# A change to a kernel

A Trainium2 kernel in Tile for eight cores. Each change is traced through the code before it is run; then its result is given, and at the end why.

## The inputs

From the reference program:

~~~python
kernel_name = 'mk_decoder_preln_d1_seqx_r4_e17f54'
~~~

The reference program's inputs, by name, type and shape, before any split over the cores:

~~~text
x: bfloat16 [4, 512, 512]
ctx_2048: bfloat16 [4, 512, 512]
L0_attn_wq: bfloat16 [512, 2048]
L0_attn_wk: bfloat16 [512, 512]
L0_attn_wv: bfloat16 [512, 512]
L0_attn_wo: bfloat16 [2048, 512]
L0_ffn_Wg: bfloat16 [512, 8]
L0_ffn_W1: bfloat16 [8, 512, 704]
L0_ffn_W3: bfloat16 [8, 512, 704]
L0_ffn_W2: bfloat16 [8, 704, 512]
L0_ffn_sw1: bfloat16 [512, 704]
L0_ffn_sw3: bfloat16 [512, 704]
L0_ffn_sw2: bfloat16 [704, 512]
~~~

## The kernel

This version passes the check below.

~~~python
import numpy as np
import ml_dtypes
import concourse.bass as bass
from concourse import mybir
from concourse.masks import make_identity
from concourse.replica_groups import get_cc_xor_peer_info
from concourse.libnrt import logical_to_physical_core_id, get_dma_mask_from_physical, CoreAddress
F32 = mybir.dt.float32
BF = mybir.dt.bfloat16
I32 = mybir.dt.int32
U32 = mybir.dt.uint32
AF = mybir.ActivationFunctionType
ALU = mybir.AluOpType
AX = mybir.AxisListType
POOL = mybir.EngineType.Pool
SPLIT = 2.0 ** 20
SUBN = 1.5 * 2.0 ** 14
GRP = [list(range(8))]
PAIR = [[0, 1], [2, 3], [4, 5], [6, 7]]
MT = [128, 128, 128, 128, 96, 96]
MO = [0, 128, 256, 384, 512, 608]
def input_shard_spec():
    b = ("core_a", "core_b")
    a = ("core_a", "core_b", "hbm")
    return {
        "x": (b, None, None),
        "ctx_2048": (b, None, None),
        "L0_attn_wq": (None, "hbm"),
        "L0_attn_wk": (None, "hbm"),
        "L0_attn_wv": (None, "hbm"),
        "L0_attn_wo": ("hbm", None),
        "L0_ffn_W1": (a, None, None),
        "L0_ffn_W3": (a, None, None),
        "L0_ffn_W2": (a, None, None),
    }
def _rope_table():
    pos = np.arange(512, dtype=np.float32)
    fr = (10000.0 ** (-np.arange(0, 64, 2, dtype=np.float32) / 64)).astype(np.float32)
    th = np.outer(fr, pos).astype(np.float32)
    cs = np.stack([np.cos(th), np.sin(th)], 1)
    return np.tile(cs, (4, 1, 1)).astype(ml_dtypes.bfloat16)
class _InOrder:
    def __init__(self, tc, eng):
        self.tc, self.eng, self.on = tc, eng, False
    def __getattr__(self, name):
        fn = getattr(self.eng, name)
        def call(*a, **k):
            ins = fn(*a, **k)
            return self.tc.keep_in_program_order(ins) if self.on else ins
        return call
def kernel(tc, ins, outs):
    nc = tc.nc
    G, SP = nc.gpsimd, nc.sync
    T, S, V = _InOrder(tc, nc.tensor), _InOrder(tc, nc.scalar), _InOrder(tc, nc.vector)
    pid = nc.partition_id(engines=[mybir.EngineType.DVE])
    par = pid % 2
    with (
        tc.sbuf_pool(name="cst", bufs=1) as cst,
        tc.sbuf_pool(name="big", bufs=1) as big,
        tc.sbuf_pool(name="wrk", bufs=2) as wrk,
        tc.sbuf_pool(name="sml", bufs=4) as sml,
        tc.psum_pool(name="psA", bufs=2) as psA,
        tc.psum_pool(name="psB", bufs=2) as psB,
        tc.psum_pool(name="psC", bufs=2) as psC,
        tc.tile_pool(name="drm", bufs=1, space=bass.MemoryType.DRAM) as drm,
    ):
        xt = big.tile([128, 4, 512], BF, name="xt")
        xsrc = ins["x"][0].rearrange("(n p) d -> p n d", p=128)
        for t in range(4):
            SP.dma_start(out=xt[:, t], in_=xsrc[:, t])
        wk = big.tile([128, 4, 256], BF, name="wk")
        SP.dma_start(out=wk[:], in_=ins["L0_attn_wk"].rearrange("(n p) d -> p n d", p=128))
        cs = cst.tile([128, 2, 512], BF, name="cs")
        SP.dma_start(out=cs[:], in_=nc.inline_tensor(_rope_table(), name="ropetab")[:])
        wq = big.tile([128, 4, 1024], BF, name="wq", tag="wqsel")
        wqs = ins["L0_attn_wq"].rearrange("(n p) d -> p n d", p=128)
        for t in range(4):
            SP.dma_start(out=wq[:, t], in_=wqs[:, t])
        wv = big.tile([128, 4, 256], BF, name="wv")
        SP.dma_start(out=wv[:], in_=ins["L0_attn_wv"].rearrange("(n p) d -> p n d", p=128))
        cx = big.tile([128, 4, 512], BF, name="cx")
        SP.dma_start(out=cx[:], in_=ins["ctx_2048"][0].rearrange("(n p) d -> p n d", p=128))
        wo = big.tile([128, 8, 512], BF, name="wo")
        SP.dma_start(out=wo[:], in_=ins["L0_attn_wo"].rearrange("(n p) d -> p n d", p=128))
        wg = cst.tile([128, 4, 16], BF, name="wg")
        SP.dma_start(out=wg[:, :, 0:8], in_=ins["L0_ffn_Wg"].rearrange("(n p) d -> p n d", p=128))
        def load_ffn(nm, a1, a3, a2):
            w1 = big.tile([128, 4, 704], BF, name=nm + "1")
            SP.dma_start(out=w1[:], in_=a1.rearrange("(n p) d -> p n d", p=128))
            w3 = big.tile([128, 4, 704], BF, name=nm + "3")
            SP.dma_start(out=w3[:], in_=a3.rearrange("(n p) d -> p n d", p=128))
            w2 = big.tile([128, 6, 512], BF, name=nm + "2")
            SP.dma_start(out=w2[:, 0:4], in_=a2[0:512].rearrange("(n p) d -> p n d", p=128))
            SP.dma_start(out=w2[0:96, 4:6], in_=a2[512:704].rearrange("(n p) d -> p n d", p=96))
            return w1, w3, w2
        sw = load_ffn("sw", ins["L0_ffn_sw1"], ins["L0_ffn_sw3"], ins["L0_ffn_sw2"])
        ew = load_ffn("ew", ins["L0_ffn_W1"][0], ins["L0_ffn_W3"][0], ins["L0_ffn_W2"][0])
        ones = cst.tile([128, 512], BF, name="ones")
        V.memset(ones[:], 1.0)
        wrm = psC.tile([128, 512], F32, name="mm")
        for _ in range(17):
            T.matmul(wrm[:], lhsT=ones[:, 0:128], rhs=ones[:], start=True, stop=True)
        ident = cst.tile([128, 128], BF, name="ident")
        make_identity(nc, ident[:])
        vx = big.tile([128, 4, 4, 65], BF, name="vx")
        def rsqrt(y, var, n, eps=1e-5):
            vh = sml.tile([128, n], F32, name="vh%d" % n)
            V.tensor_scalar(vh[:], var, eps, 0.5, ALU.add, ALU.mult)
            V.tensor_scalar(y.bitcast(I32), vh[:].bitcast(I32), -0.5, float(0x5F3759DF - (1 << 22)), ALU.mult, ALU.add)
            for _ in range(2):
                t = sml.tile([128, n], F32, name="nt%d" % n)
                if n == 1:
                    V.scalar_tensor_tensor(t[:], y, vh[:], y, ALU.mult, ALU.mult)
                else:
                    V.tensor_tensor(t[:], y, y, ALU.mult)
                    V.tensor_tensor(t[:], t[:], vh[:], ALU.mult)
                V.scalar_tensor_tensor(y, t[:], 1.5, y, ALU.subtract, ALU.mult)
            return vh
        def ln_stats(src):
            st = sml.tile([128, 6], F32, name="st")
            V.bn_stats(st[:], src)
            mv = sml.tile([128, 2], F32, name="mv")
            V.bn_aggr(mv[:], st[:])
            return mv
        def transpose4(src, dst, both=True):
            tp = psC.tile([128, 4, 128], BF, name="mm")
            for k in range(4):
                T.transpose(tp[:, k], src[:, k * 128:(k + 1) * 128], ident[:])
            if both == "act":
                S.copy(dst, tp[:])
            elif both:
                S.copy(dst[:, 0:2], tp[:, 0:2])
                V.tensor_copy(dst[:, 2:4], tp[:, 2:4])
            else:
                V.tensor_copy(dst, tp[:])
        def e4m3_round(q, d, a, b):
            V.scalar_tensor_tensor(d[:, a:b], q[:, a:b], SPLIT, q[:, a:b], ALU.mult, ALU.subtract)
            V.scalar_tensor_tensor(q[:, a:b], q[:, a:b], SPLIT, d[:, a:b], ALU.mult, ALU.subtract)
            V.tensor_scalar(q[:, a:b], q[:, a:b], SUBN, SUBN, ALU.add, ALU.subtract)
        xnT = big.tile([128, 4, 512], BF, name="xnT", tag="xnh")
        mv4 = cst.tile([128, 4, 2], F32, name="mv4")
        for t in range(4):
            st = sml.tile([128, 6], F32, name="st")
            V.bn_stats(st[:], xt[:, t])
            V.bn_aggr(mv4[:, t], st[:])
        eps = cst.tile([128, 1], F32, name="eps")
        G.memset(eps[:], 1e-5)
        rs4 = cst.tile([128, 4], F32, name="rs4")
        S.activation(rs4[:], mv4[:, :, 1], AF.Sqrt, bias=eps[:])
        V.reciprocal(rs4[:], rs4[:])
        for t in range(4):
            xn = wrk.tile([128, 512], BF, name="xn", bufs=4)
            V.tensor_scalar(xn[:], xt[:, t], mv4[:, t, 0:1], rs4[:, t:t + 1], ALU.subtract, ALU.mult)
            tp = (psC, psB)[t // 2].tile([128, 4, 128], BF, name=("mm", "pv")[t // 2])
            for k in range(4):
                T.transpose(tp[:, k], xn[:, k * 128:(k + 1) * 128], ident[:])
            (S.copy, V.tensor_copy)[t // 2](xnT[:, :, t * 128:(t + 1) * 128], tp[:])
        def proj_rope(lhs, outA, outB):
            ps = psA.tile([128, 2, 512], F32, name="big")
            for hf in range(2):
                for k in range(4):
                    T.matmul(ps[:, hf], lhsT=lhs(k, hf), rhs=xnT[:, k], start=(k == 0), stop=(k == 3))
            ab = wrk.tile([128, 2, 512], BF, name="ab")
            S.copy(ab[:], ps[:])
            c = wrk.tile([128, 2, 512], BF, name="rc")
            s = wrk.tile([128, 2, 512], BF, name="rsn")
            V.tensor_mul(c[:], ab[:], cs[:, 0:1].to_broadcast([128, 2, 512]))
            V.tensor_mul(s[:], ab[:], cs[:, 1:2].to_broadcast([128, 2, 512]))
            V.tensor_sub(outA, c[:, 0], s[:, 1])
            V.tensor_add(outB, c[:, 1], s[:, 0])
        kAB = big.tile([128, 2, 512], BF, name="kAB", tag="kx")
        wkp = big.tile([128, 4, 2, 128], BF, name="wkp")
        wk5 = wk[:].rearrange("p k (g h d) -> p k g h d", g=4, h=2)
        for h in range(2):
            G.tensor_copy(wkp[:, :, h].rearrange("p k (g d) -> p k g d", g=4), wk5[:, :, :, h])
        identf = cst.tile([128, 128], F32, name="identf")
        iot8 = cst.tile([128, 8], F32, name="iot8")
        G.iota(iot8[:], pattern=[[1, 8]], base=0, channel_multiplier=0, allow_small_or_imprecise_dtypes=True)
        own1 = cst.tile([128, 1], F32, name="own1")
        V.tensor_copy(own1[:], iot8[:, bass.ds(par, 1)])
        own0 = cst.tile([128, 1], F32, name="own0")
        V.tensor_scalar(own0[:], own1[:], -1.0, 1.0, ALU.mult, ALU.add)
        V.tensor_copy(identf[:], ident[:])
        V.memset(wg[:, :, 8:9], 1.0 / 512.0)
        ca = cst.tile([128, 16], F32, name="ca")
        V.tensor_reduce(ca[:], cx[:].rearrange("p n (b k) -> p (n b) k", b=4), axis=AX.X, op=ALU.max,
                        apply_absolute_value=True)
        proj_rope(lambda k, hf: wkp[:, k, hf], kAB[:, 0], kAB[:, 1])
        qAB = big.tile([128, 2, 4, 512], BF, name="qAB", tag="qx")
        wqp = big.tile([128, 4, 8, 128], BF, name="wqp", tag="wqx")
        for k in range(4):
            (V.tensor_copy if k == 3 else G.tensor_copy)(
                wqp[:, k].rearrange("p c (g d) -> p c g d", g=4), wq[:, k].rearrange("p (g c d) -> p c g d", g=4, c=8))
        def q_mm(half, jp, ps, parts):
            for jj, hf in parts:
                for k in range(4):
                    T.matmul(ps[:, jj, hf], lhsT=wqp[:, k, 4 * jp + 2 * jj + hf], rhs=xnT[:, k, 256 * half:256 * half + 256],
                             start=(k == 0), stop=(k == 3))
        def q_rope(half, jp, ps):
            tk = slice(256 * half, 256 * half + 256)
            ab = wrk.tile([128, 2, 2, 256], BF, name="ab")
            S.copy(ab[:], ps[:])
            c = wrk.tile([128, 2, 2, 256], BF, name="rc")
            s = wrk.tile([128, 2, 2, 256], BF, name="rsn")
            for z, dst in ((0, c), (1, s)):
                V.tensor_mul(dst[:].rearrange("p j h t -> p (j h) t"), ab[:].rearrange("p j h t -> p (j h) t"),
                             cs[:, z, tk].unsqueeze(1).to_broadcast([128, 4, 256]))
            V.tensor_sub(qAB[:, 0, 2 * jp:2 * jp + 2, tk], c[:, :, 0], s[:, :, 1])
            V.tensor_add(qAB[:, 1, 2 * jp:2 * jp + 2, tk], c[:, :, 1], s[:, :, 0])
        HALVES = ((0, 0), (0, 1), (1, 0), (1, 1))
        T.on = S.on = V.on = True
        for half, jp in ((0, 0), (0, 1), (1, 0)):
            qp = psA.tile([128, 2, 2, 256], F32, name="big")
            q_mm(half, jp, qp, HALVES)
            q_rope(half, jp, qp)
        G.memset(vx[:, :, :, 64:65], 1.0)
        def v_proj(t):
            if True:
                ps = psC.tile([128, 256], F32, name="mm")
                for k in range(4):
                    T.matmul(ps[:], lhsT=xnT[:, k, t * 128:(t + 1) * 128], rhs=wv[:, k], start=(k == 0), stop=(k == 3))
                S.copy(vx[:, t, :, 0:64], ps[:].rearrange("p (g d) -> p g d", g=4))
        pts, ob, oTs = {}, {}, {}
        QI = {1: 0, 3: 1, 0: 2, 2: 3}
        rcs = cst.tile([128, 4, 16], F32, name="rcs")
        KBS = {qb: [qb] + list(range(qb)) for qb in range(4)}
        def scores(qb, kb, gp, warm=0):
            if gp == 0:
                pts[qb, kb] = wrk.tile([128, 4, 4, 128], BF, name="pt", bufs=8)
            sp = psA.tile([128, 2, 512], F32, name="big")
            for _ in range(warm):
                T.matmul(sp[:, 0], lhsT=ones[:, 0:128], rhs=ones[:], start=True, stop=True)
            for hf in range(2):
                for g in (2 * gp, 2 * gp + 1):
                    r = slice(32 * g, 32 * g + 32)
                    T.matmul(sp[:, g % 2], lhsT=kAB[r, hf, kb * 128:(kb + 1) * 128],
                             rhs=qAB[r, hf, :, qb * 128:(qb + 1) * 128], start=(hf == 0), stop=(hf == 1),
                             tile_position=(32 * g, 0))
            sl = pts[qb, kb][:, 2 * gp:2 * gp + 2]
            S.activation(sl.rearrange("p a j q -> p (a j q)"), sp[:].rearrange("p a q -> p (a q)"), AF.Exp, scale=0.125)
            if kb == qb:
                s8 = sl.rearrange("p a j q -> p (a j) q")
                with tc.high_priority():
                    G.affine_select(out=s8, in_=s8, compare_op=ALU.is_ge, fill=0.0, base=0,
                                    pattern=[[0, 8], [1, 128]], channel_multiplier=-1)
        def attn_pv(qb, *gs):
            if 0 in gs:
                ob[qb] = wrk.tile([128, 16, 64], BF, name="o", bufs=2)
            for g in gs:
                pv = psB.tile([128, 4, 65], F32, name="pv")
                for j in range(4):
                    for kb in KBS[qb]:
                        T.matmul(pv[:, j], lhsT=pts[qb, kb][:, g, j], rhs=vx[:, kb, g], start=(kb == qb), stop=(kb == KBS[qb][-1]))
                rc = rcs[:, QI[qb], 4 * g:4 * g + 4]
                V.reciprocal(rc, pv[:, :, 64])
                V.tensor_tensor(ob[qb][:, 4 * g:4 * g + 4], pv[:, :, 0:64], rc.unsqueeze(2).to_broadcast([128, 4, 64]), ALU.mult)
        def attn_tr(qb, *hs, both=False):
            if 0 in hs:
                oTs[qb] = wrk.tile([128, 8, 128], BF, name="oT")
            o2 = ob[qb][:].rearrange("p h d -> p (h d)")
            for h in hs:
                transpose4(o2[:, 512 * h:512 * h + 512], oTs[qb][:, 4 * h:4 * h + 4], both=both)
        wps = {}
        def attn_wo(qb, *cs_):
            if 0 in cs_:
                wps[qb] = psC.tile([128, 512], F32, name="mm")
            for c in cs_:
                T.matmul(wps[qb][:], lhsT=oTs[qb][:, c], rhs=wo[:, c], start=(c == 0), stop=(c == 7))
            if 7 in cs_:
                attn_fin({3: 0, 1: 0, 2: 1, 0: 1}[qb], {3: 0, 2: 0, 1: 1, 0: 1}[qb], wps[qb])
        part = [big.tile([128, 2, 512], BF, name=f"part{i}") for i in range(2)]
        acc = [big.tile([128, 512], F32, name=f"acc{i}") for i in range(2)]
        def attn_fin(i, slot, ps):
            S.copy(part[i][:, slot], ps[:])
            own = (own1, own0)[slot]
            if slot == 1:
                xo = xt[:].rearrange("p a d -> p (a d)")[:, bass.ds((par * 2 + (1 - i)) * 512, 512)]
                V.scalar_tensor_tensor(acc[i][:], ps[:], own[:], xo, ALU.mult, ALU.add)
            else:
                V.scalar_tensor_tensor(acc[i][:], ps[:], own[:], acc[i][:], ALU.mult, ALU.add)
        recvs = [big.tile([128, 512], BF, name=f"recv{i}") for i in range(2)]
        def exchange(i):
            recv = recvs[i]
            with tc.collective(replica_groups=GRP, shared_outs=[recv[:]], sems=1, alternate_barrier_sems=True) as cc:
                (r,) = cc.sems
                for arm in tc.SwitchCoreId([POOL], n=512):
                    p = get_cc_xor_peer_info(arm.logical, 1, node_id_4=arm.node_id_4)
                    cc.remote_dma(recv[:], part[i][:, arm.logical % 2], remote_sem=r, pid=p.peer_pid,
                                  routing_id=p.peer_routing_id, dma_engine_mask=p.peer_dma_mask)
                cc.wait_inc(r, 16, acquire=[recv[:]])
        GMAX = 1e26
        flags = {}
        def guard_flag(i):
            rr = rcs[:, 2 * i:2 * i + 2].rearrange("p a h -> p (a h)")
            cl = sml.tile([128, 32], F32, name="gcl")
            V.tensor_scalar(cl[:], rr, 1.0 / GMAX, GMAX, ALU.max, ALU.min)
            ne = sml.tile([128, 32], BF, name="gne")
            V.tensor_tensor(ne[:], cl[:], rr, ALU.not_equal)
            cn = psB.tile([1, 32], F32, name="pv")
            T.matmul(cn[:], lhsT=ones[:, 0:1], rhs=ne[:], start=True, stop=True)
            fl = sml.tile([1, 1], I32, name="gfl")
            V.tensor_reduce(fl[:], cn[:], axis=AX.X, op=ALU.max)
            flags[i] = fl
        def exact_softmax(i):
            rv = nc.values_load(flags[i][0:1, 0:1], min_val=0, max_val=128)
            on = T.on
            T.on = S.on = V.on = False
            with tc.If(rv != 0):
                for qb in (1 - i, 3 - i):
                    nk = (qb + 1) * 128
                    ob[qb] = wrk.tile([128, 16, 64], BF, name="go", tag="x1")
                    with tc.For_i(0, 4, 1) as j:
                        qj = wrk.tile([128, 2, 128], BF, name="gqj", tag="x1b")
                        V.tensor_copy(qj[:].unsqueeze(2), qAB[:, :, bass.ds(j, 1), qb * 128:(qb + 1) * 128])
                        for g in range(4):
                            r = slice(32 * g, 32 * g + 32)
                            sp = psA.tile([128, 512], F32, name="big")
                            for hf in range(2):
                                T.matmul(sp[:, 0:nk], lhsT=qj[r, hf],
                                         rhs=kAB[r, hf, 0:nk], start=(hf == 0), stop=(hf == 1), tile_position=(32 * g, 0))
                            sc = wrk.tile([128, 512], F32, name="gsc", tag="ab")
                            S.copy(sc[:, 0:nk], sp[:, 0:nk])
                            G.affine_select(out=sc[:, nk - 128:nk], in_=sc[:, nk - 128:nk], compare_op=ALU.is_ge,
                                            fill=-3e38, base=0, pattern=[[-1, 128]], channel_multiplier=1)
                            mx = sml.tile([128, 1], F32, name="gmx")
                            V.tensor_reduce(mx[:], sc[:, 0:nk], axis=AX.X, op=ALU.max)
                            V.tensor_scalar(mx[:], mx[:], -0.125, None, ALU.mult)
                            p = wrk.tile([128, 512], BF, name="gp", tag="rc")
                            S.activation(p[:, 0:nk], sc[:, 0:nk], AF.Exp, bias=mx[:], scale=0.125)
                            tp = psC.tile([128, 4, 128], BF, name="mm")
                            for kb in range(qb + 1):
                                T.transpose(tp[:, kb], p[:, kb * 128:(kb + 1) * 128], ident[:])
                            pT = wrk.tile([128, 4, 128], BF, name="gpT", tag="rsn")
                            V.tensor_copy(pT[:, 0:qb + 1], tp[:, 0:qb + 1])
                            pv = psB.tile([128, 65], F32, name="pv")
                            for kb in range(qb + 1):
                                T.matmul(pv[:], lhsT=pT[:, kb], rhs=vx[:, kb, g], start=(kb == 0), stop=(kb == qb))
                            rc = sml.tile([128, 1], F32, name="grc")
                            V.reciprocal(rc[:], pv[:, 64:65])
                            V.tensor_scalar(ob[qb][:, bass.ds(j + 4 * g, 1)].rearrange("p a d -> p (a d)"), pv[:, 0:64], rc[:], None, ALU.mult)
                    attn_tr(qb, 0, 1)
                    attn_wo(qb, *range(8))
            T.on = S.on = V.on = on
        v_proj(0)
        v_proj(1)
        scores(1, 1, 0)
        qp = psA.tile([128, 2, 2, 256], F32, name="big")
        q_mm(1, 1, qp, HALVES)
        q_rope(1, 1, qp)
        scores(1, 1, 1)
        v_proj(2)
        scores(1, 0, 0)
        v_proj(3)
        scores(1, 0, 1)
        cps = psB.tile([16, 128], F32, name="pv")
        T.transpose(cps[:], ca[:], identf[:])
        cm = cst.tile([16, 1], F32, name="cm")
        V.tensor_reduce(cm[:], cps[:], axis=AX.X, op=ALU.max)
        cmb = cst.tile([16, 128], F32, name="cmb")
        V.tensor_copy(cmb[:], cm[:].to_broadcast([16, 128]))
        scores(3, 3, 0, 1)
        scores(3, 3, 1, 1)
        cps2 = psB.tile([128, 16], F32, name="pv")
        T.matmul(cps2[:], lhsT=cmb[:], rhs=identf[0:16, 0:16], start=True, stop=True)
        cinv = cst.tile([128, 16], F32, name="cinv")
        V.tensor_scalar(cinv[:], cps2[:], 1e-6, 1.0 / 448.0, ALU.max, ALU.mult)
        csc = cst.tile([128, 16], F32, name="csc")
        V.reciprocal(csc[:], cinv[:])
        wT = big.tile([128, 4, 512], BF, name="wT")
        cqa = big.tile([128, 4, 512], F32, name="cqa", tag="wqsel")
        cq, cdq = [], []
        for n in range(4):
            q = cqa[:, n]
            G.tensor_tensor(q.rearrange("p (b k) -> p b k", b=4), cx[:, n].rearrange("p (b k) -> p b k", b=4),
                            csc[:, n * 4:n * 4 + 4].unsqueeze(2).to_broadcast([128, 4, 128]), ALU.mult)
            cq.append(q)
        def ctx_round(n):
            d = wrk.tile([128, 512], F32, name="cd", tag="x1")
            e4m3_round(cq[n], d, 0, 512)
            dq = wrk.tile([128, 512], BF, name="cdq", bufs=4)
            G.tensor_tensor(dq[:].rearrange("p (b k) -> p b k", b=4), cq[n].rearrange("p (b k) -> p b k", b=4),
                            cinv[:, n * 4:n * 4 + 4].unsqueeze(2).to_broadcast([128, 4, 128]), ALU.mult)
            cdq.append(dq)
        attn_pv(1, 0, 1)
        scores(3, 0, 0)
        attn_pv(1, 2, 3)
        scores(3, 0, 1)
        attn_tr(1, 0)
        scores(3, 1, 0)
        attn_tr(1, 1)
        ctx_round(0)
        attn_wo(1, 0, 1)
        scores(3, 1, 1)
        attn_wo(1, 2, 3, 4)
        scores(3, 2, 0)
        ctx_round(1)
        attn_wo(1, 5, 6, 7)
        scores(3, 2, 1)
        scores(0, 0, 0, 1)
        ctx_round(2)
        attn_pv(3, 0)
        scores(0, 0, 1)
        attn_pv(3, 1)
        ctx_round(3)
        scores(2, 2, 0)
        attn_pv(3, 2)
        scores(2, 2, 1)
        attn_pv(3, 3)
        guard_flag(0)
        scores(2, 0, 0)
        attn_tr(3, 0, 1)
        scores(2, 0, 1)
        attn_wo(3, 0, 1, 2, 3)
        scores(2, 1, 0)
        attn_pv(0, 0, 1, 2, 3)
        attn_wo(3, 4, 5, 6, 7)
        scores(2, 1, 1)
        exact_softmax(0)
        exchange(0)
        attn_tr(0, 0, 1, both="act")
        attn_pv(2, 0, 1)
        attn_wo(0, 0, 1, 2, 3)
        attn_pv(2, 2)
        attn_wo(0, 4, 5, 6, 7)
        attn_pv(2, 3)
        guard_flag(1)
        for n in range(4):
            transpose4(cdq[n][:], wT[:, :, n * 128:(n + 1) * 128], both="act")
        gps = psC.tile([128, 4, 16], F32, name="mm")
        for k in range(4):
            for n in range(4):
                T.matmul(gps[:, k, 0:9], lhsT=cdq[n][:, k * 128:(k + 1) * 128], rhs=wg[:, n, 0:9], start=(n == 0), stop=(n == 3))
        gw = cst.tile([128, 4, 16], BF, name="gw")
        V.tensor_copy(gw[:, :, 0:9], gps[:, :, 0:9])
        cwp = psC.tile([128, 8], F32, name="mm")
        for k in range(4):
            T.matmul(cwp[:], lhsT=ones[:, 0:128], rhs=wg[:, k, 0:8], start=(k == 0), stop=(k == 3))
        cw = cst.tile([128, 8], F32, name="cw")
        V.tensor_copy(cw[:], cwp[:])
        attn_tr(2, 0, 1, both=True)
        attn_wo(2, *range(8))
        T.on = S.on = V.on = False
        exact_softmax(1)
        exchange(1)
        ustr = cst.tile([128, 128], BF, name="ustr")
        G.memset(ustr[:], 1.0)
        G.affine_select(out=ustr[:], in_=ustr[:], compare_op=ALU.is_gt, fill=0.0, base=0,
                        pattern=[[1, 128]], channel_multiplier=-1)
        em = cst.tile([128, 8], F32, name="em")
        V.tensor_reduce(em[:], identf[:].rearrange("p (t e) -> p e t", e=8), axis=AX.X, op=ALU.add)
        tpre = cst.tile([128, 16, 8], BF, name="tpre")
        V.tensor_copy(tpre[:], em[:].unsqueeze(1).to_broadcast([128, 16, 8]))
        G.affine_select(out=tpre[:], in_=tpre[:], compare_op=ALU.is_gt, fill=0.0, base=0,
                        pattern=[[8, 16], [0, 8]], channel_multiplier=-1)
        iot = cst.tile([128, 256], BF, name="iot")
        G.iota(iot[:], pattern=[[1, 256]], base=1, channel_multiplier=0, allow_small_or_imprecise_dtypes=True)
        def ffn_up(w1, w3, rhs, hT, cols):
            for m0, m1, w in ((0, 4, 128), (4, 6, 96)):
                n = m1 - m0
                pp = psA.tile([128, 2, 4, 128], F32, name="big")
                for a, ww in enumerate((w1, w3)):
                    for m in range(m0, m1):
                        for k in range(4):
                            T.matmul(pp[0:w, a, m - m0], lhsT=ww[:, k, MO[m]:MO[m] + w], rhs=rhs[:, k, cols],
                                     start=(k == 0), stop=(k == 3))
                th = wrk.tile([128, 4, 128], F32, name="th", tag="ab")
                S.activation(th[0:w, 0:n], pp[0:w, 0, 0:n], AF.Tanh, scale=0.5)
                u = wrk.tile([128, 4, 128], F32, name="sg", tag="rc")
                V.scalar_tensor_tensor(u[0:w, 0:n], th[0:w, 0:n], 1.0, pp[0:w, 0, 0:n], ALU.add, ALU.mult)
                V.scalar_tensor_tensor(hT[0:w, m0:m1, cols], u[0:w, 0:n], 0.5, pp[0:w, 1, 0:n], ALU.mult, ALU.mult)
        def ffn_down(w2, hT, c):
            ps = psC.tile([128, 512], F32, name="mm")
            for m in range(6):
                T.matmul(ps[:], lhsT=hT[0:MT[m], m, c * 128:(c + 1) * 128], rhs=w2[0:MT[m], m], start=(m == 0), stop=(m == 5))
            return ps
        x2 = big.tile([128, 2, 512], F32, name="x2")
        x3 = [big.tile([128, 512], BF, name=f"x3_{i}") for i in range(2)]
        x3T = big.tile([128, 4, 256], BF, name="x3T")
        rs3 = cst.tile([128, 2], F32, name="rs3")
        l8 = cst.tile([128, 2, 8], F32, name="l8")
        m8 = cst.tile([128, 2, 8], F32, name="m8")
        oh = cst.tile([128, 2, 8], BF, name="oh")
        xall = [big.tile([128, 8, 512], BF, name=f"xall{i}", tag=("wqx", "qx")[i]) for i in range(2)]
        ohall = cst.tile([128, 8, 16], BF, name="ohall")
        hS = big.tile([128, 6, 256], BF, name="hS")
        def stage2(i):
            lt = 1 - i
            cols = slice(lt * 128, lt * 128 + 128)
            recv = recvs[i]
            x1 = wrk.tile([128, 512], F32, name="x1")
            V.tensor_tensor(x1[:], acc[i][:], recv[:], ALU.add)
            mv = ln_stats(x1[:])
            xc = wrk.tile([128, 512], F32, name="xc", tag="rsn")
            V.tensor_scalar(xc[:], x1[:], mv[:, 0:1], None, ALU.subtract)
            am = sml.tile([128, 4], F32, name="am")
            V.tensor_reduce(am[:], xc[:].rearrange("p (b k) -> p b k", b=4), axis=AX.X, op=ALU.max,
                            apply_absolute_value=True)
            rs = sml.tile([128, 1], F32, name="rs")
            vh = rsqrt(rs[:], mv[:, 1:2], 1)
            cl = sml.tile([128, 1], F32, name="cl")
            V.tensor_scalar(cl[:], vh[:], rs[:], 2e-4, ALU.mult, ALU.mult)
            ainv = sml.tile([128, 4], F32, name="ainv")
            V.tensor_scalar(ainv[:], am[:], cl[:], 1.0 / 448.0, ALU.max, ALU.mult)
            asc = sml.tile([128, 4], F32, name="asc")
            V.reciprocal(asc[:], ainv[:])
            dsc = sml.tile([128, 4], F32, name="dsc")
            V.tensor_scalar(dsc[:], ainv[:], rs[:], None, ALU.mult)
            d = wrk.tile([128, 512], F32, name="qd", tag="ab")
            dq = wrk.tile([128, 4, 128], BF, name="adq")
            for h in range(2):
                for b in (2 * h, 2 * h + 1):
                    xb = xc[:, b * 128:(b + 1) * 128]
                    V.tensor_scalar(xb, xb, asc[:, b:b + 1], None, ALU.mult)
                e4m3_round(xc, d, 256 * h, 256 * h + 256)
                for b in (2 * h, 2 * h + 1):
                    xb = xc[:, b * 128:(b + 1) * 128]
                    if b < 3:
                        S.activation(dq[:, b], xb, AF.Copy, scale=dsc[:, b:b + 1])
                    else:
                        V.tensor_scalar(dq[:, b], xb, dsc[:, b:b + 1], None, ALU.mult)
            x1b = wrk.tile([128, 512], BF, name="x1b")
            S.copy(x1b[:], x1[:])
            x1T = wrk.tile([128, 4, 128], BF, name="x1T")
            transpose4(x1b[:], x1T[:])
            dT = wrk.tile([128, 4, 128], BF, name="dT")
            transpose4(dq[:].rearrange("p b k -> p (b k)"), dT[:])
            lg = psB.tile([128, 16], F32, name="pv")
            for k in range(4):
                T.matmul(lg[:, 0:9], lhsT=x1T[:, k], rhs=wg[:, k, 0:9], start=(k == 0), stop=False)
            for k in range(4):
                T.matmul(lg[:, 0:9], lhsT=dT[:, k], rhs=gw[:, k, 0:9], start=False, stop=(k == 3))
            ps = psC.tile([128, 512], F32, name="mm")
            for k in range(4):
                T.matmul(ps[:], lhsT=dT[:, k], rhs=wT[:, k], start=(k == 0), stop=(k == 3))
            nm = sml.tile([128, 1], F32, name="nm")
            V.tensor_scalar(nm[:], lg[:, 8:9], -1.0, None, ALU.mult)
            V.scalar_tensor_tensor(l8[:, lt], cw[:], nm[:], lg[:, 0:8], ALU.mult, ALU.add)
            V.max(m8[:, lt], l8[:, lt])
            i8 = sml.tile([128, 8], U32, name="i8")
            V.max_index(i8[:], m8[:, lt], l8[:, lt])
            ixf = sml.tile([128, 1], F32, name="ixf")
            V.tensor_copy(ixf[:], i8[:, 0:1])
            V.tensor_scalar(oh[:, lt], iot8[:], ixf[:], None, ALU.is_equal)
            V.tensor_tensor(x2[:, lt], x1[:], ps[:], ALU.add)
            mv = ln_stats(x2[:, lt])
            rsqrt(rs3[:, lt:lt + 1], mv[:, 1:2], 1)
            V.tensor_scalar(x3[lt][:], x2[:, lt], mv[:, 0:1], rs3[:, lt:lt + 1], ALU.subtract, ALU.mult)
            if i == 1:
                with tc.collective(replica_groups=GRP, shared_outs=[ohall[:]], sems=1, alternate_barrier_sems=True) as cc:
                    (r,) = cc.sems
                    inc = cc.remote_dma_broadcast_einops(ohall[:], oh[:].rearrange("p a e -> p (a e)"), remote_sem=r,
                                                         repeat="R p f -> S p R f")
                    cc.wait_inc(r, inc, acquire=[ohall[:]])
            with tc.collective(replica_groups=GRP, shared_outs=[xall[lt][:]], sems=1, alternate_barrier_sems=True) as cc:
                (r,) = cc.sems
                inc = cc.remote_dma_broadcast_einops(xall[lt][:], x3[lt][:], remote_sem=r, repeat="R p f -> S p R f")
                cc.wait_inc(r, inc, acquire=[xall[lt][:]])
            transpose4(x3[lt][:], x3T[:, :, cols])
        def shared(lt):
            ffn_up(sw[0], sw[1], x3T, hS, slice(lt * 128, lt * 128 + 128))
            ps = ffn_down(sw[2], hS, lt)
            V.tensor_tensor(x2[:, lt], x2[:, lt], ps[:], ALU.add)
        stage2(0)
        shared(1)
        stage2(1)
        shared(0)
        oha = ohall[:].rearrange("p r f -> p (r f)")
        ct = psB.tile([128, 128], F32, name="pv")
        T.matmul(ct[:], lhsT=oha, rhs=ones[:, 0:128], start=True, stop=True)
        cnt = cst.tile([128, 128], BF, name="cnt")
        S.copy(cnt[:], ct[:])
        pos = psB.tile([128, 16, 8], F32, name="pv")
        T.matmul(pos[:].rearrange("p t e -> p (t e)"), lhsT=ustr[:], rhs=oha, start=True, stop=False)
        T.matmul(pos[:].rearrange("p t e -> p (t e)"), lhsT=cnt[:], rhs=tpre[:].rearrange("p t e -> p (t e)"), start=False, stop=True)
        pm = cst.tile([128, 16], F32, name="pm")
        V.scalar_tensor_tensor(pm[:].unsqueeze(1), pos[:].rearrange("p t e -> p e t")[:, bass.ds(pid, 1)], 1.0,
                               ohall[:].rearrange("p r (l e) -> p e (r l)", e=8)[:, bass.ds(pid, 1)], ALU.add, ALU.mult)
        sel = big.tile([128, 16, 256], BF, name="sel", tag="wqsel")
        order = [2 * r + lt for lt in (1, 0) for r in range(8)]
        for n, t in enumerate(order):
            (G.tensor_scalar if n % 3 == 2 else V.tensor_scalar)(sel[:, t], iot[:], pm[:, t:t + 1], None, ALU.is_equal)
        po = cst.tile([128, 2, 8], F32, name="po")
        V.tensor_tensor(po[:].rearrange("p l e -> p (l e)"), pos[:].rearrange("p t e -> p (t e)")[:, bass.ds(pid * 16, 16)],
                        oh[:].rearrange("p l e -> p (l e)"), ALU.mult)
        pn = cst.tile([128, 2], F32, name="pn")
        V.tensor_reduce(pn[:], po[:], axis=AX.X, op=ALU.add)
        ohf = cst.tile([128, 2, 8], F32, name="ohf")
        V.tensor_tensor(ohf[:], oh[:], iot8[:].unsqueeze(1).to_broadcast([128, 2, 8]), ALU.mult)
        en = cst.tile([128, 2], F32, name="en")
        V.tensor_reduce(en[:], ohf[:], axis=AX.X, op=ALU.add)
        kp = cst.tile([128, 2], F32, name="kp")
        V.tensor_scalar(kp[:], pn[:], 256.0, None, ALU.is_lt)
        V.tensor_scalar(pn[:], pn[:], 255.0, None, ALU.min)
        V.scalar_tensor_tensor(pn[:], en[:], 256.0, pn[:], ALU.mult, ALU.add)
        fidx = cst.tile([128, 2], U32, name="fidx")
        V.tensor_copy(fidx[:], pn[:])
        xdT = big.tile([128, 4, 256], BF, name="xdT", tag="kx")
        dp = [psB.tile([128, 2, 256], F32, name="pv") for _ in range(2)]
        for n, (lt, r) in enumerate([(lt, r) for lt in (1, 0) for r in range(8)]):
            for k in range(4):
                T.matmul(dp[k // 2][:, k % 2], lhsT=xall[lt][:, r, k * 128:(k + 1) * 128], rhs=sel[:, 2 * r + lt],
                         start=(n == 0 and k % 2 == 0), stop=(n == 15 and k % 2 == 1))
        S.copy(xdT[:, 0:2], dp[0][:])
        V.tensor_copy(xdT[:, 2:4], dp[1][:])
        hE = big.tile([128, 6, 256], BF, name="hE", tag="xnh")
        oeall = drm.tile([2048, 512], BF, name="oeall")
        oev = oeall[:].rearrange("(r s p) f -> s r p f", r=8, s=2)
        oe = [big.tile([128, 512], BF, name=f"oe{c}") for c in range(2)]
        with tc.collective(replica_groups=GRP, shared_outs=[oeall[:]], sems=1, alternate_barrier_sems=True) as cc:
            (r,) = cc.sems
            inc = 0
            for c in range(2):
                ffn_up(ew[0], ew[1], xdT, hE, slice(c * 128, c * 128 + 128))
                ps = ffn_down(ew[2], hE, c)
                S.copy(oe[c][:], ps[:])
                inc += cc.remote_dma_broadcast_einops(oev[c], oe[c][:], remote_sem=r, repeat="R p f -> S R p f")
            cc.wait_inc(r, inc, acquire=[oeall[:]])
        gk = cst.tile([128, 2], F32, name="gk")
        for lt in range(2):
            nm = sml.tile([128, 1], F32, name="gnm")
            V.scalar_tensor_tensor(nm[:], m8[:, lt, 0:1], -1.0, rs3[:, lt:lt + 1], ALU.mult, ALU.mult)
            e8 = sml.tile([128, 8], F32, name="e8")
            es = sml.tile([128, 1], F32, name="es")
            S.activation(e8[:], l8[:, lt], AF.Exp, bias=nm[:], scale=rs3[:, lt:lt + 1], accum_out=es[:])
            gt_ = sml.tile([128, 1], F32, name="gt_")
            V.reciprocal(gt_[:], es[:])
            V.tensor_tensor(gk[:, lt:lt + 1], gt_[:], kp[:, lt:lt + 1], ALU.mult)
        fin = big.tile([128, 2, 512], BF, name="fin")
        gt = big.tile([128, 2, 512], BF, name="gt")
        for c in range(2):
            G.indirect_dma_start(gt[:, c], None, oeall[:], bass.IndirectOffsetOnAxis(fidx[:, c:c + 1], 0))
            V.scalar_tensor_tensor(fin[:, c], gt[:, c], gk[:, c:c + 1], x2[:, c], ALU.mult, ALU.add)
        with tc.collective(replica_groups=GRP, shared_outs=[xall[0][:], xall[1][:]], sems=1, alternate_barrier_sems=True) as cc:
            (r,) = cc.sems
            inc = 0
            for c in range(2):
                inc += cc.remote_dma_broadcast_einops(xall[c][:], fin[:, c], remote_sem=r, repeat="R p f -> S p R f")
            cc.wait_inc(r, inc, acquire=[xall[0][:], xall[1][:]])
        od = outs[0][:, :, :].rearrange("b (n p) d -> p (b n) d", p=128).rearrange("p (n c) d -> c p n d", c=2)
        for c in range(2):
            for q in range(2):
                (SP, S)[q % 2].dma_start(out=od[c][:, 4 * q:4 * q + 4], in_=xall[c][:, 4 * q:4 * q + 4])
~~~

## The check

Each version is built for the chip and then run in the instruction-level simulator with its race detector on. The run must end, and the outputs must be finite and agree with the reference within bounds. A version can fail by a data race, a semaphore race, a deadlock, NaN or inf, wrong values, a read of memory that it has not written, or a refusal by the build. The simulator fills memory that was never written with NaN and refuses most reads of bytes that still belong to an earlier tile. Tile gives a tile its slot at its first write; tiles of one tag take their slots in the order in which the code first writes them, while other ready work may be reordered; a deadlock over slots is found when the kernel is built.

## Change 1, to the kernel above

~~~diff
--- before.py
+++ after.py
@@ -288,6 +288,112 @@
                     cc.remote_dma(recv[:], part[i][:, arm.logical % 2], remote_sem=r, pid=p.peer_pid,
                                   routing_id=p.peer_routing_id, dma_engine_mask=p.peer_dma_mask)
                 cc.wait_inc(r, 16, acquire=[recv[:]])
+        x2 = big.tile([128, 2, 512], F32, name="x2")
+        x3 = [big.tile([128, 512], BF, name=f"x3_{i}") for i in range(2)]
+        x3T = big.tile([128, 4, 256], BF, name="x3T")
+        rs3 = cst.tile([128, 2], F32, name="rs3")
+        l8 = cst.tile([128, 2, 8], F32, name="l8")
+        m8 = cst.tile([128, 2, 8], F32, name="m8")
+        oh = cst.tile([128, 2, 8], BF, name="oh")
+        xall = [big.tile([128, 8, 512], BF, name=f"xall{i}", tag=("wqx", "qx")[i]) for i in range(2)]
+        ohall = cst.tile([128, 8, 16], BF, name="ohall")
+        hS = big.tile([128, 6, 256], BF, name="hS")
+        s2 = [dict(), dict()]
+        def std_of(var):
+            sd = sml.tile([128, 1], F32, name="sd")
+            S.activation(sd[:], var, AF.Sqrt, bias=eps[:])
+            return sd
+        def s2_x1(i):
+            x1 = wrk.tile([128, 512], F32, name="x1")
+            V.tensor_tensor(x1[:], acc[i][:], recvs[i][:], ALU.add)
+            s2[i]["x1"] = x1
+            s2[i]["mv"] = ln_stats(x1[:])
+        def s2_quant(i):
+            x1, mv = s2[i]["x1"], s2[i]["mv"]
+            sd = std_of(mv[:, 1:2])
+            xc = wrk.tile([128, 512], F32, name="xc", tag="rsn")
+            V.tensor_scalar(xc[:], x1[:], mv[:, 0:1], None, ALU.subtract)
+            x1b = wrk.tile([128, 512], BF, name="x1b")
+            (S.copy, S.copy)[i](x1b[:], x1[:])
+            s2[i]["x1b"] = x1b
+            am = sml.tile([128, 4], F32, name="am")
+            V.tensor_reduce(am[:], xc[:].rearrange("p (b k) -> p b k", b=4), axis=AX.X, op=ALU.max,
+                            apply_absolute_value=True)
+            cl = sml.tile([128, 1], F32, name="cl")
+            V.tensor_scalar(cl[:], sd[:], 1e-4, None, ALU.mult)
+            ainv = sml.tile([128, 4], F32, name="ainv")
+            V.tensor_scalar(ainv[:], am[:], cl[:], 1.0 / 448.0, ALU.max, ALU.mult)
+            asc = sml.tile([128, 4], F32, name="asc")
+            V.reciprocal(asc[:], ainv[:])
+            rs = sml.tile([128, 1], F32, name="rs")
+            V.reciprocal(rs[:], sd[:])
+            d = wrk.tile([128, 512], F32, name="qd", tag="ab")
+            dq = wrk.tile([128, 4, 128], BF, name="adq")
+            dsc = sml.tile([128, 4], F32, name="dsc")
+            for h in range(2):
+                for b in (2 * h, 2 * h + 1):
+                    xb = xc[:, b * 128:(b + 1) * 128]
+                    V.tensor_scalar(xb, xb, asc[:, b:b + 1], None, ALU.mult)
+                e4m3_round(xc, d, 256 * h, 256 * h + 256)
+                if h == 0:
+                    V.tensor_scalar(dsc[:], ainv[:], rs[:], None, ALU.mult)
+                for b in (2 * h, 2 * h + 1):
+                    xb = xc[:, b * 128:(b + 1) * 128]
+                    if b < 3:
+                        S.activation(dq[:, b], xb, AF.Copy, scale=dsc[:, b:b + 1])
+                    else:
+                        V.tensor_scalar(dq[:, b], xb, dsc[:, b:b + 1], None, ALU.mult)
+            s2[i]["dq"] = dq
+        def s2_x1T(i):
+            x1T = wrk.tile([128, 4, 128], BF, name="x1T")
+            transpose4(s2[i]["x1b"][:], x1T[:], both="act")
+            s2[i]["x1T"] = x1T
+        def s2_mm(i):
+            dT = wrk.tile([128, 4, 128], BF, name="dT")
+            transpose4(s2[i]["dq"][:].rearrange("p b k -> p (b k)"), dT[:], both=("act", True)[i])
+            x1T = s2[i]["x1T"]
+            lg = psB.tile([128, 16], F32, name="pv")
+            for k in range(4):
+                T.matmul(lg[:, 0:9], lhsT=x1T[:, k], rhs=wg[:, k, 0:9], start=(k == 0), stop=False)
+            for k in range(4):
+                T.matmul(lg[:, 0:9], lhsT=dT[:, k], rhs=gw[:, k, 0:9], start=False, stop=(k == 3))
+            ps = psC.tile([128, 512], F32, name="mm")
+            for k in range(4):
+                T.matmul(ps[:], lhsT=dT[:, k], rhs=wT[:, k], start=(k == 0), stop=(k == 3))
+            s2[i].update(lg=lg, ps=ps)
+        def s2_gate(i):
+            lt, lg = 1 - i, s2[i]["lg"]
+            nm = sml.tile([128, 1], F32, name="nm")
+            V.tensor_scalar(nm[:], lg[:, 8:9], -1.0, None, ALU.mult)
+            V.scalar_tensor_tensor(l8[:, lt], cw[:], nm[:], lg[:, 0:8], ALU.mult, ALU.add)
+            V.max(m8[:, lt], l8[:, lt])
+            i8 = sml.tile([128, 8], U32, name="i8")
+            V.max_index(i8[:], m8[:, lt], l8[:, lt])
+            ixf = sml.tile([128, 1], F32, name="ixf")
+            V.tensor_copy(ixf[:], i8[:, 0:1])
+            V.tensor_scalar(oh[:, lt], iot8[:], ixf[:], None, ALU.is_equal)
+        def s2_x2(i):
+            lt = 1 - i
+            V.tensor_tensor(x2[:, lt], s2[i]["x1"][:], s2[i]["ps"][:], ALU.add)
+        def s2_x3(i):
+            lt = 1 - i
+            mv = ln_stats(x2[:, lt])
+            sd = std_of(mv[:, 1:2])
+            V.reciprocal(rs3[:, lt:lt + 1], sd[:])
+            V.tensor_scalar(x3[lt][:], x2[:, lt], mv[:, 0:1], rs3[:, lt:lt + 1], ALU.subtract, ALU.mult)
+        def gather_oh():
+            with tc.collective(replica_groups=GRP, shared_outs=[ohall[:]], sems=1, alternate_barrier_sems=True) as cc:
+                (r,) = cc.sems
+                inc = cc.remote_dma_broadcast_einops(ohall[:], oh[:].rearrange("p a e -> p (a e)"), remote_sem=r,
+                                                     repeat="R p f -> S p R f")
+                cc.wait_inc(r, inc, acquire=[ohall[:]])
+        def gather_x3(lt):
+            with tc.collective(replica_groups=GRP, shared_outs=[xall[lt][:]], sems=1, alternate_barrier_sems=True) as cc:
+                (r,) = cc.sems
+                inc = cc.remote_dma_broadcast_einops(xall[lt][:], x3[lt][:], remote_sem=r, repeat="R p f -> S p R f")
+                cc.wait_inc(r, inc, acquire=[xall[lt][:]])
+        def s2_x3T(lt):
+            transpose4(x3[lt][:], x3T[:, :, lt * 128:lt * 128 + 128], both="act")
         GMAX = 1e26
         flags = {}
         def guard_flag(i):
@@ -306,31 +412,33 @@
             on = T.on
             T.on = S.on = V.on = False
             with tc.If(rv != 0):
+                go = wrk.tile([128, 1280], BF, name="go", tag="pt", bufs=8)
+                scs = [wrk.tile([128, 512], F32, name="gsc", tag="pt", bufs=8) for _ in range(2)]
+                pps = [wrk.tile([128, 2, 512], BF, name="gp", tag="pt", bufs=8) for _ in range(2)]
                 for qb in (1 - i, 3 - i):
                     nk = (qb + 1) * 128
-                    ob[qb] = wrk.tile([128, 16, 64], BF, name="go", tag="x1")
+                    ob[qb] = go[:, 0:1024].rearrange("p (h d) -> p h d", h=16)
+                    qj = go[:, 1024:1280].rearrange("p (a q) -> p a q", a=2)
                     with tc.For_i(0, 4, 1) as j:
-                        qj = wrk.tile([128, 2, 128], BF, name="gqj", tag="x1b")
-                        V.tensor_copy(qj[:].unsqueeze(2), qAB[:, :, bass.ds(j, 1), qb * 128:(qb + 1) * 128])
+                        V.tensor_copy(qj.unsqueeze(2), qAB[:, :, bass.ds(j, 1), qb * 128:(qb + 1) * 128])
                         for g in range(4):
                             r = slice(32 * g, 32 * g + 32)
                             sp = psA.tile([128, 512], F32, name="big")
                             for hf in range(2):
                                 T.matmul(sp[:, 0:nk], lhsT=qj[r, hf],
                                          rhs=kAB[r, hf, 0:nk], start=(hf == 0), stop=(hf == 1), tile_position=(32 * g, 0))
-                            sc = wrk.tile([128, 512], F32, name="gsc", tag="ab")
+                            sc, pp = scs[g % 2], pps[g % 2]
                             S.copy(sc[:, 0:nk], sp[:, 0:nk])
                             G.affine_select(out=sc[:, nk - 128:nk], in_=sc[:, nk - 128:nk], compare_op=ALU.is_ge,
                                             fill=-3e38, base=0, pattern=[[-1, 128]], channel_multiplier=1)
                             mx = sml.tile([128, 1], F32, name="gmx")
                             V.tensor_reduce(mx[:], sc[:, 0:nk], axis=AX.X, op=ALU.max)
                             V.tensor_scalar(mx[:], mx[:], -0.125, None, ALU.mult)
-                            p = wrk.tile([128, 512], BF, name="gp", tag="rc")
+                            p, pT = pp[:, 0], pp[:, 1].rearrange("p (k q) -> p k q", k=4)
                             S.activation(p[:, 0:nk], sc[:, 0:nk], AF.Exp, bias=mx[:], scale=0.125)
                             tp = psC.tile([128, 4, 128], BF, name="mm")
                             for kb in range(qb + 1):
                                 T.transpose(tp[:, kb], p[:, kb * 128:(kb + 1) * 128], ident[:])
-                            pT = wrk.tile([128, 4, 128], BF, name="gpT", tag="rsn")
                             V.tensor_copy(pT[:, 0:qb + 1], tp[:, 0:qb + 1])
                             pv = psB.tile([128, 65], F32, name="pv")
                             for kb in range(qb + 1):
@@ -424,24 +532,43 @@
         attn_wo(0, 4, 5, 6, 7)
         attn_pv(2, 3)
         guard_flag(1)
+        s2_x1(0)
+        s2_quant(0)
         for n in range(4):
             transpose4(cdq[n][:], wT[:, :, n * 128:(n + 1) * 128], both="act")
+        attn_tr(2, 0, 1, both="act")
         gps = psC.tile([128, 4, 16], F32, name="mm")
         for k in range(4):
             for n in range(4):
                 T.matmul(gps[:, k, 0:9], lhsT=cdq[n][:, k * 128:(k + 1) * 128], rhs=wg[:, n, 0:9], start=(n == 0), stop=(n == 3))
         gw = cst.tile([128, 4, 16], BF, name="gw")
-        V.tensor_copy(gw[:, :, 0:9], gps[:, :, 0:9])
-        cwp = psC.tile([128, 8], F32, name="mm")
+        S.copy(gw[:, :, 0:9], gps[:, :, 0:9])
+        attn_wo(2, *range(8))
+        cwp = psB.tile([128, 8], F32, name="pv")
         for k in range(4):
             T.matmul(cwp[:], lhsT=ones[:, 0:128], rhs=wg[:, k, 0:8], start=(k == 0), stop=(k == 3))
         cw = cst.tile([128, 8], F32, name="cw")
         V.tensor_copy(cw[:], cwp[:])
-        attn_tr(2, 0, 1, both=True)
-        attn_wo(2, *range(8))
-        T.on = S.on = V.on = False
         exact_softmax(1)
         exchange(1)
+        s2_x1T(0)
+        s2_mm(0)
+        s2_gate(0)
+        s2_x2(0)
+        s2_x1(1)
+        s2_quant(1)
+        s2_x1T(1)
+        s2_x3(0)
+        gather_x3(1)
+        s2_mm(1)
+        s2_gate(1)
+        gather_oh()
+        s2_x2(1)
+        s2_x3(1)
+        gather_x3(0)
+        s2_x3T(1)
+        s2_x3T(0)
+        T.on = S.on = V.on = False
         ustr = cst.tile([128, 128], BF, name="ustr")
         G.memset(ustr[:], 1.0)
         G.affine_select(out=ustr[:], in_=ustr[:], compare_op=ALU.is_gt, fill=0.0, base=0,
@@ -473,96 +600,11 @@
             for m in range(6):
                 T.matmul(ps[:], lhsT=hT[0:MT[m], m, c * 128:(c + 1) * 128], rhs=w2[0:MT[m], m], start=(m == 0), stop=(m == 5))
             return ps
-        x2 = big.tile([128, 2, 512], F32, name="x2")
-        x3 = [big.tile([128, 512], BF, name=f"x3_{i}") for i in range(2)]
-        x3T = big.tile([128, 4, 256], BF, name="x3T")
-        rs3 = cst.tile([128, 2], F32, name="rs3")
-        l8 = cst.tile([128, 2, 8], F32, name="l8")
-        m8 = cst.tile([128, 2, 8], F32, name="m8")
-        oh = cst.tile([128, 2, 8], BF, name="oh")
-        xall = [big.tile([128, 8, 512], BF, name=f"xall{i}", tag=("wqx", "qx")[i]) for i in range(2)]
-        ohall = cst.tile([128, 8, 16], BF, name="ohall")
-        hS = big.tile([128, 6, 256], BF, name="hS")
-        def stage2(i):
-            lt = 1 - i
-            cols = slice(lt * 128, lt * 128 + 128)
-            recv = recvs[i]
-            x1 = wrk.tile([128, 512], F32, name="x1")
-            V.tensor_tensor(x1[:], acc[i][:], recv[:], ALU.add)
-            mv = ln_stats(x1[:])
-            xc = wrk.tile([128, 512], F32, name="xc", tag="rsn")
-            V.tensor_scalar(xc[:], x1[:], mv[:, 0:1], None, ALU.subtract)
-            am = sml.tile([128, 4], F32, name="am")
-            V.tensor_reduce(am[:], xc[:].rearrange("p (b k) -> p b k", b=4), axis=AX.X, op=ALU.max,
-                            apply_absolute_value=True)
-            rs = sml.tile([128, 1], F32, name="rs")
-            vh = rsqrt(rs[:], mv[:, 1:2], 1)
-            cl = sml.tile([128, 1], F32, name="cl")
-            V.tensor_scalar(cl[:], vh[:], rs[:], 2e-4, ALU.mult, ALU.mult)
-            ainv = sml.tile([128, 4], F32, name="ainv")
-            V.tensor_scalar(ainv[:], am[:], cl[:], 1.0 / 448.0, ALU.max, ALU.mult)
-            asc = sml.tile([128, 4], F32, name="asc")
-            V.reciprocal(asc[:], ainv[:])
-            dsc = sml.tile([128, 4], F32, name="dsc")
-            V.tensor_scalar(dsc[:], ainv[:], rs[:], None, ALU.mult)
-            d = wrk.tile([128, 512], F32, name="qd", tag="ab")
-            dq = wrk.tile([128, 4, 128], BF, name="adq")
-            for h in range(2):
-                for b in (2 * h, 2 * h + 1):
-                    xb = xc[:, b * 128:(b + 1) * 128]
-                    V.tensor_scalar(xb, xb, asc[:, b:b + 1], None, ALU.mult)
-                e4m3_round(xc, d, 256 * h, 256 * h + 256)
-                for b in (2 * h, 2 * h + 1):
-                    xb = xc[:, b * 128:(b + 1) * 128]
-                    if b < 3:
-                        S.activation(dq[:, b], xb, AF.Copy, scale=dsc[:, b:b + 1])
-                    else:
-                        V.tensor_scalar(dq[:, b], xb, dsc[:, b:b + 1], None, ALU.mult)
-            x1b = wrk.tile([128, 512], BF, name="x1b")
-            S.copy(x1b[:], x1[:])
-            x1T = wrk.tile([128, 4, 128], BF, name="x1T")
-            transpose4(x1b[:], x1T[:])
-            dT = wrk.tile([128, 4, 128], BF, name="dT")
-            transpose4(dq[:].rearrange("p b k -> p (b k)"), dT[:])
-            lg = psB.tile([128, 16], F32, name="pv")
-            for k in range(4):
-                T.matmul(lg[:, 0:9], lhsT=x1T[:, k], rhs=wg[:, k, 0:9], start=(k == 0), stop=False)
-            for k in range(4):
-                T.matmul(lg[:, 0:9], lhsT=dT[:, k], rhs=gw[:, k, 0:9], start=False, stop=(k == 3))
-            ps = psC.tile([128, 512], F32, name="mm")
-            for k in range(4):
-                T.matmul(ps[:], lhsT=dT[:, k], rhs=wT[:, k], start=(k == 0), stop=(k == 3))
-            nm = sml.tile([128, 1], F32, name="nm")
-            V.tensor_scalar(nm[:], lg[:, 8:9], -1.0, None, ALU.mult)
-            V.scalar_tensor_tensor(l8[:, lt], cw[:], nm[:], lg[:, 0:8], ALU.mult, ALU.add)
-            V.max(m8[:, lt], l8[:, lt])
-            i8 = sml.tile([128, 8], U32, name="i8")
-            V.max_index(i8[:], m8[:, lt], l8[:, lt])
-            ixf = sml.tile([128, 1], F32, name="ixf")
-            V.tensor_copy(ixf[:], i8[:, 0:1])
-            V.tensor_scalar(oh[:, lt], iot8[:], ixf[:], None, ALU.is_equal)
-            V.tensor_tensor(x2[:, lt], x1[:], ps[:], ALU.add)
-            mv = ln_stats(x2[:, lt])
-            rsqrt(rs3[:, lt:lt + 1], mv[:, 1:2], 1)
-            V.tensor_scalar(x3[lt][:], x2[:, lt], mv[:, 0:1], rs3[:, lt:lt + 1], ALU.subtract, ALU.mult)
-            if i == 1:
-                with tc.collective(replica_groups=GRP, shared_outs=[ohall[:]], sems=1, alternate_barrier_sems=True) as cc:
-                    (r,) = cc.sems
-                    inc = cc.remote_dma_broadcast_einops(ohall[:], oh[:].rearrange("p a e -> p (a e)"), remote_sem=r,
-                                                         repeat="R p f -> S p R f")
-                    cc.wait_inc(r, inc, acquire=[ohall[:]])
-            with tc.collective(replica_groups=GRP, shared_outs=[xall[lt][:]], sems=1, alternate_barrier_sems=True) as cc:
-                (r,) = cc.sems
-                inc = cc.remote_dma_broadcast_einops(xall[lt][:], x3[lt][:], remote_sem=r, repeat="R p f -> S p R f")
-                cc.wait_inc(r, inc, acquire=[xall[lt][:]])
-            transpose4(x3[lt][:], x3T[:, :, cols])
         def shared(lt):
             ffn_up(sw[0], sw[1], x3T, hS, slice(lt * 128, lt * 128 + 128))
             ps = ffn_down(sw[2], hS, lt)
             V.tensor_tensor(x2[:, lt], x2[:, lt], ps[:], ALU.add)
-        stage2(0)
         shared(1)
-        stage2(1)
         shared(0)
         oha = ohall[:].rearrange("p r f -> p (r f)")
         ct = psB.tile([128, 128], F32, name="pv")
~~~

### Trace

1. Hunks in order.
 - Hunk 1 (after `exchange`): moves the declarations of `x2`, `x3`, `x3T`, `rs3`, `l8`, `m8`, `oh`, `xall`, `ohall` and `hS` upward. It splits `stage2` into `s2_x1`, `s2_quant`, `s2_x1T`, `s2_mm`, `s2_gate`, `s2_x2`, `s2_x3`, `gather_oh`, `gather_x3` and `s2_x3T`, and replaces Newton `rsqrt` by a ScalarE Sqrt plus a VectorE reciprocal (new tag `sd`).
 - Hunk 2 (`exact_softmax`): `go`, two `gsc` and two `gp` take tag `pt`; `gqj` and `gpT` become views.
 - Hunk 3 (schedule): tile 0's first parts run before `exact_softmax(1)`; `cwp` goes from psC to psB; some evacuations go to ScalarE; the program-order flag stays on to the end of the stage.
 - Hunk 4: removes the old `stage2` and its two calls.

2. Shapes in tag `pt`. The slot is `[128, 4, 4, 128]` BF, 4096 B per partition. `go` is 1280*2 = 2560 B, `gsc` is 512*4 = 2048 B, `gp` is 2*512*2 = 2048 B. The slot size does not grow. The views fill `go` exactly: 0:1024 is 16*64 and 1024:1280 is 2*128. Tag `x1` keeps 2048 B through `cd` and `x1`. The only new tag is `sd` with four tiny buffers, while `vh1` and `nt1` disappear; space closes.

3. Do five extra `pt` tiles find slots in `exact_softmax(0)`? By then ten probability tiles have been written: (1,1), (1,0), (3,3), (3,0), (3,1), (3,2), (0,0), (2,2), (2,0), (2,1). The readers `attn_pv(1,...)`, `attn_pv(3,...)` and `attn_pv(0, 0, 1, 2, 3)` all stand before the call. The three tiles of qb 2 stay live, since `attn_pv(2, 0, 1)` comes after. 3 + 5 = 8 = `bufs=8`: an exact fit, with nothing waiting on a later instruction. In `exact_softmax(1)` the readers of qb 2 have also passed, so 0 + 5 are live. No slot cycle here.

4. Are these tiles held safely across loops? `go` and the others are created inside the `If`, first written inside the first `For_i`, and used again in the second. The former `go` was likewise created outside its loop, written inside it and read by `attn_tr` after it. The new tiles also span the second loop. With static `g`, `scs[g % 2]` goes 0,1,0,1 per trip, and Tile orders each reuse by its access history. How the builder places such a release is not printed, so a small doubt stays.

5. Operands inside the branch. `ob[qb]` is now an AP; `ob[qb][:].rearrange("p h d -> p (h d)")` and `ob[qb][:, bass.ds(j + 4 * g, 1)]` index an AP, as `xt[:].rearrange(...)[:, bass.ds(...)]` does. `qj[r, hf]` starts at partition 32g and agrees with `tile_position=(32 * g, 0)`. `pT[:, 0:qb+1]` is written from `tp` before the matmuls read `pT[:, kb]`. `p` and `pT` are disjoint halves of one tile. Legal.

6. Why the tags had to move: `x1(0)` and `x1b(0)` are now live across `exact_softmax(1)`. Does the branch still claim tags `x1` or `x1b`? No, every such allocation is gone, so `x1` goes four `cd` tiles, then `x1(0)`, `x1(1)` in two slots. `x1b`, `adq`, `x1T` and `dT` have two tiles each in two slots. `rsn` and `ab` hold at most two. Closed.

7. PSUM slots with T, S and V in program order. psC before the branch: four `cdq` transposes, two from `attn_tr(2)`, `gps`, `wps[2]`; each is evacuated by an S or V line standing before the second-next first write. `gps` leaves by `S.copy(gw...)`, `wps[2]` by `attn_fin`. Then come the x1T(0) transpose, the dT(0) transpose, `ps(0)`, the x1T(1) transpose, the dT(1) transpose, `ps(1)` and two x3T. The dT(1) transpose needs the slot of `ps(0)`, freed by `s2_x2(0)`, printed earlier. psB: `cn`, `cwp`, `lg(0)`, `lg(1)`; `lg(0)` is read by `s2_gate(0)` before `lg(1)`. No PSUM tile is live on entry to the second branch. Every wait points backward in program order.

8. Does in-order VectorE block on a collective that needs VectorE? `s2_x1(0)` reads `recvs[0]`, so V stalls until `exchange(0)` arrives. That exchange sends `part[0]`, written by `S.copy(part[i][:, slot], ps[:])` for qb 1 and 3 or by the first branch, all earlier on every core. `s2_x1(1)` waits for `exchange(1)`, whose source `part[1]` is finished by `attn_wo(2, *range(8))` and the second branch, earlier too. `gather_x3(1)` needs `x3[1]` from `s2_x3(0)`, and `gather_oh` needs both halves of `oh`, with `s2_gate(0)` and `s2_gate(1)` above it. No cycle within or across cores.

9. Semaphores. The collective order was exchange 0, exchange 1, x3 of lt 1, `oh`, x3 of lt 0; it is the same now, so the alternation of barrier semaphores has the same parity. Each gather keeps its own `wait_inc(r, inc, ...)` and `acquire`, and the removed block took only its own waits. The builder's barrier code is not printed; no printed line changes it.

10. `xall[1]` shares `qx` with `qAB`, and `exact_softmax(1)` reads `qAB`. Could the gather land on it early? `xall[1]` is declared earlier but first written in `gather_x3(1)`, after the branch, and takes its slot only then. `xall[0]` takes `wqx`, whose last reader was `q_mm(1, 1, ...)`. Closed by the placement of the write.

11. Does tile 0 read something the second branch rewrites? `s2_x1(0)` uses `acc[0]` and `recvs[0]`. The branch runs qb 0 and 2, whose map in `attn_wo` gives i = 1, so it touches `acc[1]` and `part[1]` only. `s2_x1(1)` comes after branch and exchange. Closed.

12. Values. Formerly `cl = vh*rs*2e-4` with `vh = 0.5*(var+eps)`, which is 1e-4*sqrt(var+eps); now `cl = sd*1e-4`. The reciprocal of `sd` gives the positive root, as two sign-flipping Newton steps did. The Trainium skill's ScalarE page has ACTIVATE computing `func(scale * in + bias)`, so `bias=eps[:]` gives sqrt(var+1e-5), and measures Sqrt at up to 58 ULP on [1,2), a few parts in a million, far below bf16 resolution. `dsc` is written in the h == 0 pass, after the rounding and before its first reader.

13. First reads under each name: `eps` from `G.memset` early; `gw`, `cw` and `wT` are set before `s2_mm(0)` and `s2_gate(0)`; `x1b` and `dq` come from `s2_quant`; `x1T` precedes `s2_mm`; `rs3` is written in `s2_x3` before the final `nm`. `x3T` columns 128:256 and 0:128 are written before `shared(1)` and `shared(0)`, and `x2` before both. `wg[:, k, 0:8]` still feeds `cwp`. Nothing is read unwritten.

14. Legality of moved evacuations: `S.copy` of `gps` and of transposes reads PSUM and writes SBUF, which the skill's PSUM page allows ScalarE. No Pool instruction gained a PSUM operand. `lg` keeps one group: `start` at the first matmul only, `stop` at the last.

15. Weighing: no certain fault was met. The riskiest new access is the five `pt` tiles of `exact_softmax(0)` beside the live qb 2 tiles; the exact fit of eight is closed by `attn_pv(0, 0, 1, 2, 3)` standing before the call. What remains is builder handling of tiles spanning two loops, which would show as a slot deadlock. The forecast is a pass.

Verdict before the run: it passes the check (chance of passing: 83 in 100).

### Result

The version passed the check.

## Why change 1 passed

A near version deadlocked:

~~~text
concourse.bass_interp.DeadlockException: Deadlock detected!
Tile gqj_1859 (needed by I-1845, BassTileConditionalBlock from kernel.py::414) is waiting for a slot of tag 'x1b' of pool 'wrk' (bufs=2); only 1 of that tag's slots is held (by x1b_1727), but this control-flow block can't start until as many are free as its body uses.
If the tiles on a line above must be live at the same time, raise bufs= for their tag or give some of them another tag.
Core 0, ins I-2118, BassTileSwitchBlock from kernel.py::286 deadlocked waiting for instruction I-2114, InstTensorCopy from kernel.py::48 to complete in instruction I-2118
[cut]
~~~

From that version to this one (the hunks that bear on the fault; 2 others are left out):

~~~diff
--- before.py
+++ after.py
@@ -413,10 +413,13 @@
             T.on = S.on = V.on = False
             with tc.If(rv != 0):
+                go = wrk.tile([128, 1280], BF, name="go", tag="pt", bufs=8)
+                scs = [wrk.tile([128, 512], F32, name="gsc", tag="pt", bufs=8) for _ in range(2)]
+                pps = [wrk.tile([128, 2, 512], BF, name="gp", tag="pt", bufs=8) for _ in range(2)]
                 for qb in (1 - i, 3 - i):
                     nk = (qb + 1) * 128
-                    ob[qb] = wrk.tile([128, 16, 64], BF, name="go", tag="x1")
+                    ob[qb] = go[:, 0:1024].rearrange("p (h d) -> p h d", h=16)
+                    qj = go[:, 1024:1280].rearrange("p (a q) -> p a q", a=2)
                     with tc.For_i(0, 4, 1) as j:
-                        qj = wrk.tile([128, 2, 128], BF, name="gqj", tag="x1b")
-                        V.tensor_copy(qj[:].unsqueeze(2), qAB[:, :, bass.ds(j, 1), qb * 128:(qb + 1) * 128])
+                        V.tensor_copy(qj.unsqueeze(2), qAB[:, :, bass.ds(j, 1), qb * 128:(qb + 1) * 128])
                         for g in range(4):
                             r = slice(32 * g, 32 * g + 32)
~~~

The place most easily broken is `exact_softmax(1)`, because `s2_quant(0)` now stands before it. `x1b(0)` is written there, but its only reader, the transpose in `s2_x1T(0)`, stands after the branch; likewise `x1(0)` is read last by `s2_x2(0)`.

In the near version the branch took `gqj` from tag `x1b` (`bufs=2`). The rule is the message's own: a control-flow block "can't start until as many are free as its body uses". The body makes one `gqj` for each of two `qb`, and the block still waited with only one of the two slots held, so it needed both while `x1b_1727` held one. The holder's release comes after the block, so neither could move. `go` shared tag `x1` with `x1(0)` in the same way, though the message does not name that pair.

Here `go`, the two `gsc` and the two `gp` take `tag="pt", bufs=8`, and `qj` is the view `go[:, 1024:1280]`, so nothing in the branch claims `x1` or `x1b`. Five `pt` slots are free at both entries: at `exact_softmax(0)` only the three tiles of qb 2 are live, since `attn_pv(0, 0, 1, 2, 3)` is above it, and at `exact_softmax(1)` none are.

The old kernel kept these tags safe because `stage2(0)` ran wholly after both branches.

On a chip. No chip run of this version is shown, and a pass in the simulator leaves that open.

The trace in hindsight. The forecast was right. Step 6 decided it: it says `x1(0)` and `x1b(0)` live across `exact_softmax(1)` and that the branch no longer claims their tags. Step 3 supplies the other half: 3 live plus 5 new is 8. Recounted, both hold. Neither step stated the message's rule that the whole block waits for all its slots at its start; the counts meet that rule too. Step 4 rested on a guess about how the builder treats tiles spanning two loops, and step 9 on barrier code not printed. The pass settles both for the build and the simulated run.

To carry over. When work is moved ahead of a Tile control-flow block, list the tiles it leaves live across the block and check, for each tag the body uses, that enough slots are free at the block's start.
